# A change to a kernel

A Trainium2 kernel in raw Bass. Each change is traced through the code before it is run; then its result is given, and at the end why.

## The inputs

From the reference program:

~~~python
kernel_name = 'mk_seq_postln_d1_jaxref_r8_1ee367'
_drawn_inputs = setup_inputs
def setup_inputs(seed: int=0):
    np.random.seed(seed)
    _w = jnp.asarray
    def _L0_attn_setup():
        import jax, jax.numpy as jnp
        import numpy as np
        K_FACTOR = 0.5
        key = jax.random.key(seed)
        k1, k2, k3, k4 = jax.random.split(key, 4)
        B, S, H, I = (1, 256, 512, 1376)
        x = jax.random.normal(k1, (B, S, H), dtype=jnp.float32)
        w_gate = jax.random.normal(k2, (I, H), dtype=jnp.float32) * 0.02
        w_up = jax.random.normal(k3, (I, H), dtype=jnp.float32) * 0.02
        w_down = jax.random.normal(k4, (H, I), dtype=jnp.float32) * 0.02
        return {'x': x, 'w_gate': w_gate, 'w_up': w_up, 'w_down': w_down}
    _L0_attn_in = _L0_attn_setup()
    def _L0_ffn_setup():
        import jax, jax.numpy as jnp
        import numpy as np
        HD, M = (512, 1792)
        key = jax.random.key(seed)
        k_x, k_g, k_u, k_d = jax.random.split(key, 4)
        scale = 1.0 / np.sqrt(HD)
        x = jax.random.normal(k_x, (4, 256, HD), dtype=jnp.float16)
        W_gate = jax.random.normal(k_g, (M, HD), dtype=jnp.float16) * jnp.float16(scale)
        W_up = jax.random.normal(k_u, (M, HD), dtype=jnp.float16) * jnp.float16(scale)
        W_down = jax.random.normal(k_d, (HD, M), dtype=jnp.float16) * jnp.float16(1.0 / np.sqrt(M))
        return {'x': x, 'W_gate': W_gate, 'W_up': W_up, 'W_down': W_down}
    _L0_ffn_in = _L0_ffn_setup()
    _d = {'L0_attn_x': _L0_attn_in['x'], 'L0_attn_w_gate': _L0_attn_in['w_gate'], 'L0_attn_w_up': _L0_attn_in['w_up'], 'L0_attn_w_down': _L0_attn_in['w_down'], 'L0_ffn_W_gate': _L0_ffn_in['W_gate'], 'L0_ffn_W_up': _L0_ffn_in['W_up'], 'L0_ffn_W_down': _L0_ffn_in['W_down']}
    _x0 = _d['L0_attn_x']
    _d['L0_attn_x'] = jax.random.normal(jax.random.fold_in(jax.random.key(seed), 1), (4, 256, 512), dtype=_x0.dtype)
    del _x0
    return _d
def setup_inputs(seed=0):
    import zlib
    import numpy as np
    out = dict(_drawn_inputs(seed))
    spreads = {}
    factors = {}
    for name, (base, spread) in spreads.items():
        noise = np.random.default_rng([zlib.crc32(name.encode()), seed]).standard_normal(out[name].shape)
        drawn = base * np.exp(spread * noise) if base else spread * noise
        out[name] = jnp.asarray(drawn.astype(out[name].dtype))
    for name, factor in factors.items():
        out[name] = (out[name] * factor).astype(out[name].dtype)
    return out
~~~

## The kernel

This version passes the check below. Parts that the changes do not touch are left out, as marked.

~~~python
import concourse.bass as bass
from concourse import mybir
from contextlib import ExitStack
def build(nc, x, w_gate, w_up, w_down, v_gate, v_up, v_down, out):
    f32, f32r = mybir.dt.float32, mybir.dt.float32r
    f16, i32, i8 = mybir.dt.float16, mybir.dt.int32, mybir.dt.int8
    ALU, ACT = mybir.AluOpType, mybir.ActivationFunctionType
    P = 128
    HD = x.shape[2]
    TOK = x.shape[0] * x.shape[1]
    NT = TOK // P
    KB = HD // P
    I = w_gate.shape[0]
    IB = -(-I // P)
    IW = [min(P, I - P * b) for b in range(IB)]
    CH = [(c, min(c + 512, I)) for c in range(0, I, 512)]
    NC_ = len(CH)
    GRP = [list(range(4 * g, min(4 * g + 4, IB))) for g in range(NC_)]
    ZERO = I // 2
    M2 = v_gate.shape[0]
    MB = M2 // P
    HALF = TOK // 2
    TH = HALF // P
    UP = 1024.0
    EPS = 1e-5
    START, SLOPE, AIM, NEAR = 0.782, 655.0, ZERO + 8, 7.5
    PASSES = 4
    xf = x.rearrange("b s h -> (b s) h")
    of = out.rearrange("b s h -> (b s) h")
    x2_dram = nc.dram_tensor("x2_scratch", [TOK, HD], f32).ap()
    ctx = ExitStack()
    with ctx:
        base = -(-nc.sbuf_base // 64) * 64
        at = [base]
        def place(name, shape, dt, size, offset=None):
            if offset is None:
                offset = at[0]
                at[0] += -(-size // 32) * 32
            return nc.alloc_sbuf_tensor_at(name, [P] + shape, dt, offset=offset), offset
# ... lines 40 to 64 left out
        ht_lo = [place(f"ht_lo{i}", [4, P], f32r, 2048)[0] for i in range(2)]
# ... lines 66 to 74 left out
        assert at[0] <= nc.sbuf_usable_end, (at[0], nc.sbuf_usable_end)
        ng, _ = place("ng", [MB, HD], f16, 0, A0)
        nu, _ = place("nu", [MB, HD], f16, 0, A0 + MB * HD * 2)
        nd, _ = place("nd", [KB, M2], f16, 0, A0 + 2 * MB * HD * 2)
        vgu, _ = place("vgu", [2 * KB, M2], f16, 0, B0)
        res = [place(f"res{j}", [HD], f32, 0, B0 + 2 * KB * M2 * 2 + j * HD * 4)[0] for j in range(TH)]
        vd, _ = place("vd", [MB, HD], f32r, 0, C0)
        C1 = C0 + MB * HD * 4
        h2_hi = [place(f"h2_hi{i}", [HALF], f32r, 0, C1 + i * 2048)[0] for i in range(2)]
        h2_lo = [place(f"h2_lo{i}", [HALF], f32r, 0, C1 + 4096 + i * 2048)[0] for i in range(2)]
        sg = [place(f"sg{i}", [HALF], f32, 0, XI0 + i * 2048)[0] for i in range(2)]
        h2 = [place(f"h2{i}", [HALF], f32, 0, XT0 + i * 2048)[0] for i in range(2)]
        x2t = [place("x2t_hi", [KB, TOK], f16, 0, N2)[0], place("x2t_lo", [KB, TOK], f16, 0, S0)[0]]
        cols = iter(range(64))
        def col(n=1):
            c = [next(cols) for _ in range(n)]
            return small[:, c[0]:c[-1] + 1]
        half_c, one_c, good, keep, below, cnt, jj, jok = (col() for _ in range(8))
        abs_sum, sign_sum, err, far, step, neg_t, unit, unit2 = (col() for _ in range(8))
# ... lines 94 to 99 left out
        def bank(name):
            return ctx.enter_context(nc.psum_tensor(name, [P, 512], f32))
        gu = [bank(f"gu{i}") for i in range(3)]
        tp = [bank(f"tp{i}") for i in range(3)]
        dn = bank("dn")
        xb = bank("xb")
        g2, u2, t2gu, t2d = gu[0], gu[1], xb, gu[2]
        acc = [tp[0], tp[1], tp[2], dn]
        sem = {}
        def S(name):
            if name not in sem:
                sem[name] = ctx.enter_context(nc.semaphore(name))
            return sem[name]
        CR = {"sel_done": 1, "y_done": 1, "ht_lo": 3, "d_mm": 2, "x2_saved": 16}
        def done(name, n):
            return n + CR.get(name, 0)
        TURNS = NT - 2
        def turns(eng, body):
            with eng.Fori(0, TURNS - 1, 2) as i:
                body(i, 0)
                body(i + 1, 1)
        def prologue():
            n = 5
            for k in range(n):
                yield ("w", k)
            yield ("x", 0)
            yield ("x", 1)
            for kind, t in (("g", 0), ("g", 1), ("u", 0)):
                for c in range(NC_):
                    for k in range(KB):
                        yield ("mm", kind, t, c, k)
                        if n < N_ALL:
                            yield ("w", n)
                            n += 1
            assert n == N_ALL
        def steps2(eng, fn, halfway=lambda: None):
            for q in range(2):
                fn(q, q % 2, 0)
            with eng.Fori(2, MB - 3, 2) as i:
                fn(i, 0, 0)
                fn(i + 1, 1, 0)
            fn(MB - 2, 0, 0)
            fn(MB - 1, 1, 0)
            halfway()
            for q in range(2):
                fn(MB + q, q, 1)
            with eng.Fori(MB + 2, 2 * MB - 3, 2) as i:
                fn(i, 0, 1)
                fn(i + 1, 1, 1)
            fn(2 * MB - 2, 0, 1)
            fn(2 * MB - 1, 1, 1)
        def nat_rows(src, b):
            return src[P * b:P * b + IW[b], :]
        NSLAB = 10
        def slab_view(n):
            return nat[n % 3]
        def prologue_groups():
            for w in range(2):
# ... lines 158 to 162 left out
        GROUPS = list(prologue_groups())
        N_WG, N_WU, N_ALL = IB, 2 * IB, len(GROUPS)
        def slab_of(g):
            return 3 * g[1] + g[2] // 4 if g[0] == "gu" else 6 + g[1]
        last_group_of_slab = {slab_of(g): n for n, g in enumerate(GROUPS)}
        def group_dst(g):
            n = GROUPS.index(g)
            if g[0] == "gu":
                hi, lo = ((wg_hi, wg_lo), (wu_hi, wu_lo))[g[1]]
                b = g[2]
                c = slice(P * b, P * b + IW[b])
                src = tp[n % 3][:, :].rearrange("p (k c) -> p k c", k=KB)[:, :, 0:IW[b]]
                return hi[:, :, c], lo[:, :, c], src
            bl = GRP[g[2]]
            c = slice(P * g[1], P * g[1] + P)
            src = tp[n % 3][:, 0:P * len(bl)].rearrange("p (k c) -> p k c", c=P)
            return wd_hi[:, bl[0]:bl[-1] + 1, c], wd_lo[:, bl[0]:bl[-1] + 1, c], src
        X2T_AT = {0: TH, 1: TH + 1, MB - 2: TH + 2, MB - 1: TH + 3}
        vg_v = v_gate.rearrange("(m p) h -> p m h", p=P)
        vu_v = v_up.rearrange("(m p) h -> p m h", p=P)
        vd_v = v_down.rearrange("(b p) m -> p b m", p=P)
        NG_SPLIT = [0, 2, 7, MB]
        block = ctx.enter_context(nc.Block())
        @block.sync
        def _(eng):
            eng.nop().then_inc(S("x2_saved"), 16)
            for n in range(NSLAB):
                if n >= 3:
                    eng.wait_ge(S("w_tr"), last_group_of_slab[n - 3] + 1)
                dst, s = slab_view(n), S(f"slab{n}")
                if n < 6:
                    src = (w_gate, w_up)[n // 3]
                    bl = GRP[n % 3]
                    full = [b for b in bl if IW[b] == P]
                    eng.dma_start(dst[:, 0:HD * len(full)].rearrange("p (b h) -> p b h", h=HD),
                                  src[P * full[0]:P * full[-1] + P, :].rearrange("(b p) h -> p b h", p=P)
                                  ).then_inc(s, 16)
                    for b in bl[len(full):]:
                        o = HD * (b - bl[0])
                        eng.dma_start(dst[0:IW[b], o:o + HD], nat_rows(src, b)).then_inc(s, 16)
                else:
                    hb = n - NC_ * 2
                    eng.dma_start(dst[:, 0:I], w_down[P * hb:P * hb + P, :]).then_inc(s, 16)
            def load_next(t, p):
                eng.wait_ge(S("x_tr"), t + 1)
                eng.wait_ge(S("x_loaded"), 16 * t + 32)
                eng.dma_start(x_in[p][:, :], xf[bass.ds(t * P + 2 * P, P), :]).then_inc(S("x_loaded"), 16)
            def load_residual(t):
                eng.wait_ge(S("y_done"), t + 1)
                eng.dma_start(x_res[:, :], xf[bass.ds(t * P, P), :]).then_inc(S("xr_loaded"), 16)
            def save_x2(t):
                eng.wait_ge(S("x2_done"), t + 1)
                eng.dma_start(x2_dram[bass.ds(t * P, P), :], x2[:, :]).then_inc(S("x2_saved"), 16)
            def turn(t, p):
                load_next(t, p)
                load_residual(t)
                save_x2(t)
# ... lines 220 to 234 left out
            for half in range(2):
# ... lines 236 to 239 left out
                if half == 0:
                    eng.wait_ge(S("out"), 16 * TH)
                    for j in range(TH):
                        t = TH + j
# ... lines 244 to 294 left out
            def turn(t, p, more=True):
                search_moves(t + 1, range(2, PASSES), 1 - p, True)
                rstd_of(t)
                if more:
                    search_start(t + 2)
                    search_moves(t + 2, range(2), p, True)
# ... lines 301 to 308 left out
        def _(eng):
            def x_hi(t, p):
                eng.wait_ge(S("x_tr"), t + 1)
                eng.activation(xt_hi[p][:, :, :], xb[:, :].rearrange("p (k c) -> p k c", k=KB),
                               ACT.Copy).then_inc(S("xt_hi"), 1)
            def weights_hi(n):
                hi, _, src = group_dst(GROUPS[n])
                eng.wait_ge(S("w_tr"), n + 1)
                eng.activation(hi, src, ACT.Copy).then_inc(S("w_hi"), 1)
            def silu(t, p, c):
                lo, hi = CH[c]
# ... lines 320 to 325 left out
            def count(t, p, n):
                eng.wait_ge(S("thr"), t * (PASSES + 1) + n + 1)
                eng.wait_ge(S("abs_done"), t + 1)
                eng.activation(signs[:, :], a_buf[p][:, :], ACT.Sign, bias=neg_t,
                               accum_out=sign_sum).then_inc(S("counted"), 1)
            def h_hi(t, g, b):
                eng.wait_ge(S("ht_tr"), 3 * t + g + 1)
                eng.wait_ge(S("d_mm"), 3 * t + g + 1)
                w = P * len(GRP[g])
                eng.activation(ht_hi[b][:, 0:len(GRP[g]), :],
                               tp[g][:, 0:w].rearrange("p (k c) -> p k c", c=P),
                               ACT.Copy).then_inc(S("ht_hi"), 1)
            for t in range(2):
                if t:
                    eng.wait_ge(S("x_loaded"), 16 * t)
                eng.dma_start(x_in[t][:, :], xf[P * t:P * t + P, :]).then_inc(S("x_loaded"), 16)
            counts = {("g", 1, 1): (0, 0), ("g", 1, 4): (0, 1), ("g", 1, 7): (0, 2), ("g", 1, 10): (0, 3),
                      ("u", 0, 4): (1, 0), ("u", 0, 8): (1, 1)}
            for e in prologue():
                if e[0] == "w":
                    weights_hi(e[1])
                elif e[0] == "x":
                    x_hi(e[1], e[1])
                else:
                    _, kind, t, c, k = e
                    if kind == "g" and k == KB - 1:
                        silu(t, t, c)
                        if c == NC_ - 1:
                            absolute(t, t)
                    if (kind, t, KB * c + k) in counts:
                        tile, n = counts[kind, t, KB * c + k]
                        count(tile, tile, n)
            h_hi(0, 0, 0)
            def turn(t, p, more=True):
                q = 1 - p
                if more:
                    eng.wait_ge(S("u_mm"), 3 * t + 3)
                    x_hi(t + 2, p)
                h_hi(t, 1, q)
                count(t + 1, q, 2)
                count(t + 1, q, 3)
                h_hi(t, 2, p)
                if more:
                    eng.wait_ge(S("h_done"), 3 * t + 3)
                    for c in range(NC_):
                        silu(t + 2, p, c)
                    absolute(t + 2, p)
                    count(t + 2, p, 0)
                    count(t + 2, p, 1)
                    h_hi(t + 1, 0, q)
            turns(eng, turn)
            turn(NT - 2, 0, more=False)
            def x2t_copy(t):
                eng.wait_ge(S("x2t_tr"), t + 1)
                src = t2gu[:, :].bitcast(f16).rearrange("p (a k c) -> p a k c", a=2, c=P)
                for part in range(2):
                    ins = eng.activation(x2t[part][:, :, P * t:P * t + P], src[:, part], ACT.Copy)
                ins.then_inc(S("x2t_ev"), 1)
            def vgu_copy(m):
                eng.wait_ge(S("vgu_tr"), m + 1)
                src = t2gu[:, :].bitcast(f16).rearrange("p (j c) -> p j c", c=P)
                eng.activation(vgu[:, :, bass.ds(m * P, P)], src, ACT.Copy).then_inc(S("vgu_ev"), 1)
            def gate2(q, p):
                eng.wait_ge(S("g2_mm"), q + 1)
                if not (isinstance(q, int) and q < 2):
                    eng.wait_ge(S("h2_done"), q - 1)
                eng.activation(sg[p][:, :], g2[:, :], ACT.Silu, scale=1.0 / UP).then_inc(S("sg_done"), 1)
            def h2_high(q, p):
                eng.wait_ge(S("h2_done"), q + 1)
                if not (isinstance(q, int) and q < 2):
                    eng.wait_ge(S("dn_mm"), 4 * q - 4)
                eng.activation(h2_hi[p][:, :], h2[p][:, :], ACT.Copy).then_inc(S("h2_hi"), 1)
            eng.wait_ge(S("h_done"), 3 * (NT - 1))
            for t in range(TH):
                x2t_copy(t)
            eng.wait_ge(S("u_mm"), 3 * NT)
            vgu_copy(0)
            gate2(0, 0)
            vgu_copy(1)
            for g in range(NC_):
                h_hi(NT - 1, g, (NT - 1 + g) % 2)
            eng.wait_ge(S("d_mm"), done("d_mm", 3 * NT))
            def step2(q, p, half):
                if not (isinstance(q, int) and q == 0):
                    gate2(q, p)
                if half == 0 and not (isinstance(q, int) and q >= MB - 2):
                    vgu_copy(q + 2)
                if isinstance(q, int) and q in X2T_AT:
                    x2t_copy(X2T_AT[q])
                h2_high(q, p)
            steps2(eng, step2)
        @block.vector
        def _(eng):
            v = nc.vector
            for name, n in CR.items():
                if name in ("sel_done", "y_done", "ht_lo"):
                    eng.nop().then_inc(S(name), n)
            def x_low(t, p):
# ... lines 424 to 426 left out
            def weights_lo(n):
                hi, lo, src = group_dst(GROUPS[n])
                eng.wait_ge(S("w_hi"), n + 1)
                v.tensor_tensor(lo, src, hi, ALU.subtract).then_inc(S("w_lo"), 1)
            def select(t, p, part=None):
                a = a_buf[p]
                if part in (None, 0):
                    eng.wait_ge(S("thr"), t * (PASSES + 1) + PASSES + 1)
                    eng.wait_ge(S("abs_done"), t + 1)
                    v.tensor_scalar(h_buf[:, :], a[:, :], pos_t[p], None, ALU.is_lt, ALU.add, accum_out=cnt)
                    eng.drain()
                if part in (None, 1):
                    v.scalar_tensor_tensor(h_buf[:, :], a[:, :], pos_t[p], a[:, :], ALU.is_lt, ALU.mult)
                    eng.drain()
                if part in (None, 2):
                    v.tensor_scalar(jj, cnt, float(ZERO + 1), None, ALU.subtract)
                    v.max(top[:, 0:8], h_buf[:, :])
                    eng.drain()
                if part in (None, 3):
                    v.tensor_scalar(jok, jj, 14.5, None, ALU.is_le)
                    v.match_replace(h_buf[:, :], top[:, 0:8], h_buf[:, :], -1.0)
                    eng.drain()
                if part in (None, 4):
                    v.max(top[:, 8:16], h_buf[:, :])
                    eng.drain()
                    v.scalar_tensor_tensor(h_buf[:, 0:16], rank[:, 1:17], jj, top[:, :], ALU.is_equal,
                                           ALU.mult, accum_out=keep)
                    v.scalar_tensor_tensor(h_buf[:, 16:32], rank[:, 0:16], jj, top[:, :], ALU.is_equal,
                                           ALU.mult, accum_out=below)
                    eng.drain()
                    v.tensor_scalar(good, keep, below, jok, ALU.is_gt, ALU.mult).then_inc(S("sel_done"), 1)
            def up_times_s(t, p, c):
                lo, hi = CH[c]
                eng.wait_ge(S("u_mm"), 3 * t + c + 1)
                eng.wait_ge(S("abs_done"), t + 1)
                v.tensor_tensor(s_buf[p][:, lo:hi], gu[c][:, 0:hi - lo], s_buf[p][:, lo:hi],
                                ALU.mult).then_inc(S("u_mul"), 1)
            def settle(t, p):
                a, found_f = a_buf[p], found.bitcast(f32)
                eng.wait_ge(S("flag_mm"), t + 1)
                bk = tp[0] if isinstance(t, int) and t == NT - 1 else xb
                v.tensor_copy(n_good[0:1, :], bk[0:1, 0:1]).then_inc(S("flag_read"), 1)
                eng.drain()
                n = eng.value_load(n_good[0:1, :], min_val=0, max_val=P)
                with eng.If(n != P):
                    v.memset(bit.bitcast(f32), 2.0)
                    v.memset(found, 0)
                    eng.drain()
                    with eng.Fori(0, 31):
                        v.tensor_tensor(tried, found, bit, ALU.bitwise_or)
                        eng.drain()
                        v.tensor_scalar(h_buf[:, :], a[:, :], tried.bitcast(f32), None, ALU.is_lt,
                                        ALU.add, accum_out=cnt)
                        eng.drain()
                        v.tensor_scalar(le, cnt, ZERO - 0.5, None, ALU.is_le)
                        eng.drain()
                        v.tensor_scalar(gain, bit, le, None, ALU.mult)
                        eng.drain()
                        v.tensor_tensor(found, found, gain, ALU.bitwise_or)
                        v.tensor_scalar(bit, bit, 1, None, ALU.logical_shift_right)
                        eng.drain()
                    v.tensor_scalar(h_buf[:, :], a[:, :], found_f, None, ALU.is_lt, ALU.add, accum_out=cnt)
                    eng.drain()
                    v.tensor_scalar(tie_m, cnt, -1.0, float(ZERO), ALU.mult, ALU.add)
                    v.tensor_scalar(h_buf[:, :], a[:, :], found_f, None, ALU.is_equal)
                    eng.drain()
                    v.tensor_tensor_scan(h_buf[:, :], h_buf[:, :], h_buf[:, :], 0.0, ALU.add, ALU.max)
                    eng.drain()
                    v.tensor_scalar(h_buf[:, :], h_buf[:, :], tie_m, None, ALU.is_le)
                    eng.drain()
                    v.scalar_tensor_tensor(h_buf[:, :], a[:, :], found_f, h_buf[:, :], ALU.is_equal, ALU.mult)
                    eng.drain()
                    v.scalar_tensor_tensor(a[:, :], h_buf[:, :], -3e38, a[:, :], ALU.mult, ALU.add)
                    v.tensor_copy(keep, found_f)
                    eng.drain()
                with eng.Else():
                    eng.nop()
                eng.drain()
            def hidden(t, p, c):
                lo, hi = CH[c]
                v.scalar_tensor_tensor(h_buf[:, lo:hi], a_buf[p][:, lo:hi], keep, s_buf[p][:, lo:hi],
                                       ALU.is_ge, ALU.mult).then_inc(S("h_done"), 1)
            def h_low(t, g, b):
                eng.wait_ge(S("ht_hi"), 3 * t + g + 1)
                w, n = P * len(GRP[g]), len(GRP[g])
                v.tensor_tensor(ht_lo[b][:, 0:n, :], tp[g][:, 0:w].rearrange("p (k c) -> p k c", c=P),
                                ht_hi[b][:, 0:n, :], ALU.subtract).then_inc(S("ht_lo"), 1)
            def norm(t):
                eng.wait_ge(S("d_mm"), done("d_mm", 3 * t + 3))
                eng.wait_ge(S("xr_loaded"), 16 * t + 16)
                eng.wait_ge(S("x2_saved"), 16 * t + 16)
                v.tensor_tensor(x2[:, :], dn[:, :], x_res[:, :], ALU.add).then_inc(S("y_done"), 1)
                eng.drain()
                v.bn_stats(stats, x2[:, :])
                eng.drain()
                v.bn_aggr(mv, stats)
                eng.drain()
                v.tensor_scalar(var_e, mv[:, 1:2], EPS, None, ALU.add).then_inc(S("var_done"), 1)
                eng.wait_ge(S("rstd"), t + 1)
                v.tensor_scalar(x2[:, :], x2[:, :], mv[:, 0:1], rstd, ALU.subtract, ALU.mult
                                ).then_inc(S("x2_done"), 1)
                eng.drain()
                hi = x16[:, bass.ds(t * 2 * HD, HD)]
                lo = x16[:, bass.ds(t * 2 * HD + HD, HD)]
                v.tensor_scalar(hi, x2[:, :], UP, None, ALU.mult)
                eng.drain()
                v.scalar_tensor_tensor(lo, x2[:, :], UP, hi, ALU.mult, ALU.subtract).then_inc(S("x16"), 1)
            parts = {("u", 0, k): n for n, k in enumerate((0, 2, 4, 6, 8))}
            for e in prologue():
                if e == ("mm", "u", 0, 0, 0):
                    eng.wait_ge(S("consts"), 1)
                if e[0] == "w":
                    weights_lo(e[1])
                elif e[0] == "x":
                    x_low(e[1], e[1])
                else:
                    _, kind, t, c, k = e
                    if (kind, t, KB * c + k) in parts:
                        select(0, 0, parts[kind, t, KB * c + k])
                    if kind == "u" and k == KB - 1:
                        up_times_s(0, 0, c)
            settle(0, 0)
# ... lines 549 to 552 left out
            def turn(t, p, more=True):
                q = 1 - p
                if more:
                    x_low(t + 2, p)
                h_low(t, 1, q)
                h_low(t, 2, p)
                select(t + 1, q)
                if more:
                    norm(t)
                up_times_s(t + 1, q, 0)
                if more:
                    settle(t + 1, q)
                    hidden(t + 1, q, 0)
                up_times_s(t + 1, q, 1)
                if more:
                    eng.drain()
                    hidden(t + 1, q, 1)
                    h_low(t + 1, 0, q)
                up_times_s(t + 1, q, 2)
                if more:
                    eng.drain()
                    hidden(t + 1, q, 2)
            turns(eng, turn)
            turn(NT - 2, 0, more=False)
            settle(NT - 1, 1)
            for c in range(NC_):
                hidden(NT - 1, 1, c)
            norm(NT - 2)
            def vd_copy(m):
                eng.wait_ge(S("vd_tr"), m + 1)
                v.tensor_copy(vd[:, bass.ds(m, 1), :].rearrange("p a c -> p (a c)"),
                              t2d[:, 0:HD // 2].bitcast(f16)).then_inc(S("vd_ev"), 1)
            def h2_mul(q, p):
                eng.wait_ge(S("sg_done"), q + 1)
                eng.wait_ge(S("u2_mm"), q + 1)
                if not (isinstance(q, int) and q < 2):
                    eng.wait_ge(S("h2_hi"), q - 1)
                v.scalar_tensor_tensor(h2[p][:, :], u2[:, :], 1.0 / UP, sg[p][:, :], ALU.mult,
                                       ALU.mult).then_inc(S("h2_done"), 1)
            def h2_low(q, p):
                eng.wait_ge(S("h2_hi"), q + 1)
                v.tensor_tensor(h2_lo[p][:, :], h2[p][:, :], h2_hi[p][:, :],
                                ALU.subtract).then_inc(S("h2_lo"), 1)
            h2_mul(0, 0)
            for g in range(NC_):
                h_low(NT - 1, g, (NT - 1 + g) % 2)
            norm(NT - 1)
            def step2(q, p, half):
                at_ = q if isinstance(q, int) else None
                if half == 0:
                    vd_copy(q)
                if at_ != 0:
                    h2_mul(q, p)
                h2_low(q, p)
                if at_ in (MB, MB + 1):
                    for j in ((0, 1), (2, 3))[at_ - MB]:
                        statistics(j)
                    if at_ == MB + 1:
                        for j in range(TH):
                            normalise(0, j)
            def residual(half, j):
                n = 4 * MB + 0 if half == 0 else 8 * MB
                eng.wait_ge(S("dn_mm"), n - TH + j + 1 if half == 0 else n - 2 * TH + 2 * (j + 1))
                if j == 0:
                    eng.wait_ge(S("res"), 16 * TH * (half + 1))
                v.tensor_tensor(res[j][:, :], acc[j][:, :], res[j][:, :], ALU.add).then_inc(S("y2_done"), 1)
            def statistics(j):
                eng.drain()
                v.bn_stats(stats2, res[j][:, :])
                eng.drain()
                v.bn_aggr(mv2[j], stats2)
                eng.drain()
                v.tensor_scalar(var_e2[:, j:j + 1], mv2[j][:, 1:2], EPS, None, ALU.add
                                ).then_inc(S("var2_done"), 1)
            def normalise(half, j):
                eng.wait_ge(S("rstd2"), TH * half + j + 1)
                v.tensor_scalar(res[j][:, :], res[j][:, :], mv2[j][:, 0:1], rstd2[:, j:j + 1],
                                ALU.subtract, ALU.mult).then_inc(S("o_done"), 1)
            steps2(eng, step2, halfway=lambda: [residual(0, j) for j in range(TH)])
            for j in range(TH):
                residual(1, j)
                statistics(j)
                if j:
                    normalise(1, j - 1)
            normalise(1, TH - 1)
        @block.tensor
        def _(eng):
            eng.nop().then_inc(S("d_mm"), CR["d_mm"])
            def x_transpose(t, p):
                eng.wait_ge(S("x_loaded"), 16 * t + 16)
                if isinstance(t, int) and t < 2:
                    if t:
                        eng.wait_ge(S("xt_lo"), t)
                else:
                    eng.wait_ge(S("flag_read"), t - 1)
                for k in range(KB):
                    ins = eng.transpose(xb[:, P * k:P * k + P], x_in[p][:, P * k:P * k + P], ident[:, :])
                ins.then_inc(S("x_tr"), 1)
            def weights_transpose(n):
                g = GROUPS[n]
                s = slab_of(g)
                src, bk = slab_view(s), tp[n % 3]
                eng.wait_ge(S(f"slab{s}"), 32 if s < 6 and s % 3 == 2 else 16)
                if n >= 3:
                    eng.wait_ge(S("w_lo"), n - 2)
                if g[0] == "gu":
                    b = g[2]
                    o, w = HD * (b % 4), IW[b]
                    for k in range(KB):
                        ins = eng.transpose(bk[:, P * k:P * k + w], src[0:w, o + P * k:o + P * k + P],
                                            ident[0:w, 0:w])
                else:
                    for k, b in enumerate(GRP[g[2]]):
                        ins = eng.transpose(bk[0:IW[b], P * k:P * k + P], src[:, P * b:P * b + IW[b]],
                                            ident[:, :])
# ... lines 668 to 703 left out
            def up(t, p, c):
                for k in range(KB):
                    up_block(t, p, c, k)
            def count_good(t, bk):
                eng.wait_ge(S("sel_done"), done("sel_done", t + 1))
                eng.matmul(bk[0:1, 0:1], good, one_c, start=True, stop=True).then_inc(S("flag_mm"), 1)
            def h_transpose(t, g):
                eng.wait_ge(S("h_done"), 3 * t + g + 1)
                eng.wait_ge(S("ht_lo"), 3 * t + g + 1)
                for k, b in enumerate(GRP[g]):
                    ins = eng.transpose(tp[g][0:IW[b], P * k:P * k + P], h_buf[:, P * b:P * b + IW[b]],
                                        ident[:, :])
                ins.then_inc(S("ht_tr"), 1)
            def down(t, g, b_):
                eng.wait_ge(S("ht_lo"), done("ht_lo", 3 * t + g + 1))
                if g == 0:
                    eng.wait_ge(S("y_done"), t + 1)
                for k, b in enumerate(GRP[g]):
                    w = IW[b]
                    hi, lo = ht_hi[b_][0:w, k, :], ht_lo[b_][0:w, k, :]
                    eng.matmul(dn[:, :], hi, wd_hi[0:w, b, :], start=(b == 0), stop=False)
                    eng.matmul(dn[:, :], hi, wd_lo[0:w, b, :], start=False, stop=False)
                    ins = eng.matmul(dn[:, :], lo, wd_hi[0:w, b, :], start=False, stop=(b == IB - 1))
                ins.then_inc(S("d_mm"), 1)
# ... lines 728 to 739 left out
            def turn(t, p, more=True):
                q = 1 - p
                if more:
                    x_transpose(t + 2, p)
                h_transpose(t, 1)
                down(t, 0, p)
                h_transpose(t, 2)
                down(t, 1, q)
                down(t, 2, p)
                if more:
                    gate(t + 2, p)
                    up(t + 1, q, 0)
                    count_good(t + 1, xb)
                    up(t + 1, q, 1)
                    h_transpose(t + 1, 0)
                    up(t + 1, q, 2)
            turns(eng, turn)
            turn(NT - 2, 0, more=False)
            def x2t_transpose(t):
                eng.wait_ge(S("x16"), t + 1)
                if t:
                    eng.wait_ge(S("x2t_ev"), t)
                bk = t2gu[:, :].bitcast(f16)
                for j in range(2 * KB):
                    ins = eng.transpose(bk[:, P * j:P * j + P],
                                        x16[:, t * 2 * HD + P * j:t * 2 * HD + P * j + P], ident16[:, :])
                ins.then_inc(S("x2t_tr"), 1)
            def vgu_transpose(m):
                if not (isinstance(m, int) and m == 0):
                    eng.wait_ge(S("vgu_ev"), m)
                bk = t2gu[:, :].bitcast(f16)
                for w, src in enumerate((ng, nu)):
                    for k in range(KB):
                        o = (w * KB + k) * P
                        ins = eng.transpose(bk[:, o:o + P],
                                            src[:, bass.ds(m, 1), P * k:P * k + P].rearrange("p a c -> p (a c)"),
                                            ident16[:, :])
                ins.then_inc(S("vgu_tr"), 1)
            def vd_transpose(m):
                if not (isinstance(m, int) and m == 0):
                    eng.wait_ge(S("vd_ev"), m)
                bk = t2d[:, :].bitcast(f16)
                for hb in range(KB):
                    ins = eng.transpose(bk[:, P * hb:P * hb + P], nd[:, hb, bass.ds(m * P, P)], ident16[:, :])
                ins.then_inc(S("vd_tr"), 1)
            def gate_up2(q, m, half):
                tok = slice(half * HALF, half * HALF + HALF)
                for w, bk in enumerate((g2, u2)):
                    if not (isinstance(q, int) and q == 0):
                        eng.wait_ge(S(("sg_done", "h2_done")[w]), q)
                    for k in range(KB):
                        for part in range(2):
                            ins = eng.matmul(bk[:, :], vgu[:, w * KB + k, bass.ds(m * P, P)],
                                             x2t[part][:, k, tok], start=(k + part == 0),
                                             stop=(k == KB - 1 and part == 1))
                    ins.then_inc(S(("g2_mm", "u2_mm")[w]), 1)
            def down2(q, m, p, j, first, last):
                if first and q:
                    eng.wait_ge(S("y2_done"), j + 1)
                c = slice(P * j, P * j + P)
                rhs = vd[:, bass.ds(m, 1), :].rearrange("p a c -> p (a c)")
                eng.matmul(acc[j][:, :], h2_hi[p][:, c], rhs, start=first, stop=False)
                eng.matmul(acc[j][:, :], h2_lo[p][:, c], rhs, start=False, stop=last
                           ).then_inc(S("dn_mm"), 1)
            T = NT - 1
            for c in range(NC_):
                up(T, 1, c)
                x2t_transpose(c)
            x2t_transpose(TH - 1)
            eng.wait_ge(S("n2_0"), 32)
            eng.wait_ge(S("x2t_ev"), TH)
            vgu_transpose(0)
            count_good(T, tp[0])
            eng.wait_ge(S("vgu_ev"), 1)
            eng.wait_ge(S("u_mul"), 3 * NT)
            gate_up2(0, 0, 0)
            vgu_transpose(1)
            eng.wait_ge(S("flag_read"), NT)
            h_transpose(T, 0)
            h_transpose(T, 1)
            down(T, 0, 1)
            h_transpose(T, 2)
            down(T, 1, 0)
            down(T, 2, 1)
            eng.wait_ge(S("n2_1"), 32)
            eng.wait_ge(S("nd"), 16)
            def step2(q, p, half):
                m = q - half * MB
                at_ = q if isinstance(q, int) else None
                if half == 0 and not (at_ is not None and at_ >= MB - 2):
                    if at_ is not None and at_ - 1 in X2T_AT:
                        eng.wait_ge(S("x2t_ev"), X2T_AT[at_ - 1] + 1)
                    vgu_transpose(q + 2)
                if half == 0:
                    vd_transpose(q)
                if at_ in X2T_AT:
                    eng.wait_ge(S("vgu_ev"), min(at_ + 3, MB))
                    x2t_transpose(X2T_AT[at_])
                if at_ == MB - 1:
                    eng.wait_ge(S("x2t_ev"), NT)
                    gate_up2(q + 1, 0, 1)
                elif at_ != 2 * MB - 1:
                    if half == 0:
                        eng.wait_ge(S("vgu_ev"), q + 2)
                    gate_up2(q + 1, m + 1, half)
                if half == 0:
                    eng.wait_ge(S("vd_ev"), q + 1)
                if at_ == 2 * MB - 2:
                    return
                eng.wait_ge(S("h2_lo"), q + 1)
                for j in range(TH):
                    if at_ == 2 * MB - 1:
                        down2(q - 1, m - 1, 1 - p, j, False, False)
                    if at_ == 0 and j == TH - 1:
                        eng.wait_ge(S("y_done"), done("y_done", NT))
                    down2(q, m, p, j, at_ in (0, MB), at_ in (MB - 1, 2 * MB - 1))
                if at_ == 1:
                    eng.wait_ge(S("n2_2"), 32)
                    eng.wait_ge(S("x2t_ev"), TH + 2)
            steps2(eng, step2)
_INS = ['L0_attn_x', 'L0_attn_w_gate', 'L0_attn_w_up', 'L0_attn_w_down',
        'L0_ffn_W_gate', 'L0_ffn_W_up', 'L0_ffn_W_down']
_OUTS = [((4, 256, 512), 'float32')]
def kernel(**inputs):
    import numpy as _np
    import concourse.bacc as _bacc
    from concourse import mybir as _mybir
    from concourse.bass_utils import run_bass_kernel_spmd as _run
    nc = _bacc.Bacc("TRN2", target_bir_lowering=False, num_devices=1)
    arrays, args = {}, []
    for name in _INS:
        a = _np.ascontiguousarray(inputs[name])
        arrays[f"in_{name}_dram"] = a
        args.append(nc.dram_tensor(f"in_{name}_dram", a.shape, _mybir.dt.from_np(a.dtype), kind="ExternalInput").ap())
    for i, (shape, dtype) in enumerate(_OUTS):
        dt = _mybir.dt.from_np(_np.dtype(dtype))
        args.append(nc.dram_tensor(f"out_{i}_dram", shape, dt, kind="ExternalOutput").ap())
# ... lines 877 to 880 left out
~~~

## The check

Each version is built for the chip and then run in the instruction-level simulator with its race detector on. The run must end, and the outputs must be finite and agree with the reference within bounds. A version can fail by a data race, a semaphore race, a deadlock, NaN or inf, wrong values, a read of memory that it has not written, or a refusal by the build. The simulator fills memory that was never written with NaN and refuses most reads of bytes that still belong to an earlier tile. The race detector takes semaphore waits and drains, with what follows from them, as order. Queue order serves between TensorE's matmuls and transposes, except in the row-tile case below; on another engine it does not order a compute instruction's write after an earlier compute instruction's read, whatever the distance. It also counts as data races, when nothing orders them, two engines on one PSUM bank and 32-partition quadrant, reads included; two matmuls from different row tiles of one tiling mode into one bank and quadrant; and two Pool instructions in which different Q7 cores both read or both write the same 16 partitions, the cores being counted from each operand's start partition. A wait on an engine's compute instruction covers its earlier compute instructions. Most reads of SBUF or PSUM bytes last written under another tensor's name are refused, padding included.

## Change 1, to the kernel above

~~~diff
--- before.py
+++ after.py
@@ -21,6 +21,7 @@
     MB = M2 // P
     HALF = TOK // 2
     TH = HALF // P
+    LAST = 2 * MB - 4
     UP = 1024.0
     EPS = 1e-5
     START, SLOPE, AIM, NEAR = 0.782, 655.0, ZERO + 8, 7.5
@@ -80,8 +81,8 @@
         res = [place(f"res{j}", [HD], f32, 0, B0 + 2 * KB * M2 * 2 + j * HD * 4)[0] for j in range(TH)]
         vd, _ = place("vd", [MB, HD], f32r, 0, C0)
         C1 = C0 + MB * HD * 4
-        h2_hi = [place(f"h2_hi{i}", [HALF], f32r, 0, C1 + i * 2048)[0] for i in range(2)]
-        h2_lo = [place(f"h2_lo{i}", [HALF], f32r, 0, C1 + 4096 + i * 2048)[0] for i in range(2)]
+        h2_hi = [place(f"h2_hi{i}", [HALF], f32r, 0, C1 + i * 2048)[0] for i in range(4)]
+        h2_lo = [place(f"h2_lo{i}", [HALF], f32r, 0, C1 + 8192 + i * 2048)[0] for i in range(4)]
         sg = [place(f"sg{i}", [HALF], f32, 0, XI0 + i * 2048)[0] for i in range(2)]
         h2 = [place(f"h2{i}", [HALF], f32, 0, XT0 + i * 2048)[0] for i in range(2)]
         x2t = [place("x2t_hi", [KB, TOK], f16, 0, N2)[0], place("x2t_lo", [KB, TOK], f16, 0, S0)[0]]
@@ -105,6 +106,8 @@
         xb = bank("xb")
         g2, u2, t2gu, t2d = gu[0], gu[1], xb, gu[2]
         acc = [tp[0], tp[1], tp[2], dn]
+        def x2t_bank(t):
+            return tp[1 + t % 2] if t < 4 else t2gu
         sem = {}
         def S(name):
             if name not in sem:
@@ -143,11 +146,11 @@
             halfway()
             for q in range(2):
                 fn(MB + q, q, 1)
-            with eng.Fori(MB + 2, 2 * MB - 3, 2) as i:
+            with eng.Fori(MB + 2, LAST - 1, 2) as i:
                 fn(i, 0, 1)
                 fn(i + 1, 1, 1)
-            fn(2 * MB - 2, 0, 1)
-            fn(2 * MB - 1, 1, 1)
+            for q in range(LAST, 2 * MB):
+                fn(q, q % 2, 1)
         def nat_rows(src, b):
             return src[P * b:P * b + IW[b], :]
         NSLAB = 10
@@ -177,7 +180,9 @@
             c = slice(P * g[1], P * g[1] + P)
             src = tp[n % 3][:, 0:P * len(bl)].rearrange("p (k c) -> p k c", c=P)
             return wd_hi[:, bl[0]:bl[-1] + 1, c], wd_lo[:, bl[0]:bl[-1] + 1, c], src
-        X2T_AT = {0: TH, 1: TH + 1, MB - 2: TH + 2, MB - 1: TH + 3}
+        def slot(q, p):
+            return q - LAST if isinstance(q, int) and q >= LAST else p
+        X2T_AT = {0: (TH,), 1: (TH + 1,), MB - 2: (TH + 2, TH + 3)}
         vg_v = v_gate.rearrange("(m p) h -> p m h", p=P)
         vu_v = v_up.rearrange("(m p) h -> p m h", p=P)
         vd_v = v_down.rearrange("(b p) m -> p b m", p=P)
@@ -194,6 +199,11 @@
                     src = (w_gate, w_up)[n // 3]
                     bl = GRP[n % 3]
                     full = [b for b in bl if IW[b] == P]
+                    if n == 0:
+                        eng.dma_start(dst[:, 0:HD], nat_rows(src, 0)).then_inc(S("first"), 16)
+                        eng.dma_start(dst[:, HD:4 * HD].rearrange("p (b h) -> p b h", h=HD),
+                                      src[P:4 * P, :].rearrange("(b p) h -> p b h", p=P)).then_inc(s, 16)
+                        continue
                     eng.dma_start(dst[:, 0:HD * len(full)].rearrange("p (b h) -> p b h", h=HD),
                                   src[P * full[0]:P * full[-1] + P, :].rearrange("(b p) h -> p b h", p=P)
                                   ).then_inc(s, 16)
@@ -336,10 +346,8 @@
                                tp[g][:, 0:w].rearrange("p (k c) -> p k c", c=P),
                                ACT.Copy).then_inc(S("ht_hi"), 1)
             for t in range(2):
-                if t:
-                    eng.wait_ge(S("x_loaded"), 16 * t)
                 eng.dma_start(x_in[t][:, :], xf[P * t:P * t + P, :]).then_inc(S("x_loaded"), 16)
-            counts = {("g", 1, 1): (0, 0), ("g", 1, 4): (0, 1), ("g", 1, 7): (0, 2), ("g", 1, 10): (0, 3),
+            counts = {("g", 1, 1): (0, 0), ("g", 1, 3): (0, 1), ("g", 1, 6): (0, 2), ("g", 1, 8): (0, 3),
                       ("u", 0, 4): (1, 0), ("u", 0, 8): (1, 1)}
             for e in prologue():
                 if e[0] == "w":
@@ -363,8 +371,8 @@
                     x_hi(t + 2, p)
                 h_hi(t, 1, q)
                 count(t + 1, q, 2)
+                h_hi(t, 2, p)
                 count(t + 1, q, 3)
-                h_hi(t, 2, p)
                 if more:
                     eng.wait_ge(S("h_done"), 3 * t + 3)
                     for c in range(NC_):
@@ -377,7 +385,7 @@
             turn(NT - 2, 0, more=False)
             def x2t_copy(t):
                 eng.wait_ge(S("x2t_tr"), t + 1)
-                src = t2gu[:, :].bitcast(f16).rearrange("p (a k c) -> p a k c", a=2, c=P)
+                src = x2t_bank(t)[:, :].bitcast(f16).rearrange("p (a k c) -> p a k c", a=2, c=P)
                 for part in range(2):
                     ins = eng.activation(x2t[part][:, :, P * t:P * t + P], src[:, part], ACT.Copy)
                 ins.then_inc(S("x2t_ev"), 1)
@@ -392,14 +400,15 @@
                 eng.activation(sg[p][:, :], g2[:, :], ACT.Silu, scale=1.0 / UP).then_inc(S("sg_done"), 1)
             def h2_high(q, p):
                 eng.wait_ge(S("h2_done"), q + 1)
-                if not (isinstance(q, int) and q < 2):
+                if not (isinstance(q, int) and (q < 2 or q >= LAST + 2)):
                     eng.wait_ge(S("dn_mm"), 4 * q - 4)
-                eng.activation(h2_hi[p][:, :], h2[p][:, :], ACT.Copy).then_inc(S("h2_hi"), 1)
+                eng.activation(h2_hi[slot(q, p)][:, :], h2[p][:, :], ACT.Copy).then_inc(S("h2_hi"), 1)
             eng.wait_ge(S("h_done"), 3 * (NT - 1))
-            for t in range(TH):
+            for t in range(TH - 1):
                 x2t_copy(t)
             eng.wait_ge(S("u_mm"), 3 * NT)
             vgu_copy(0)
+            x2t_copy(TH - 1)
             gate2(0, 0)
             vgu_copy(1)
             for g in range(NC_):
@@ -411,7 +420,8 @@
                 if half == 0 and not (isinstance(q, int) and q >= MB - 2):
                     vgu_copy(q + 2)
                 if isinstance(q, int) and q in X2T_AT:
-                    x2t_copy(X2T_AT[q])
+                    for t in X2T_AT[q]:
+                        x2t_copy(t)
                 h2_high(q, p)
             steps2(eng, step2)
         @block.vector
@@ -511,7 +521,7 @@
                 w, n = P * len(GRP[g]), len(GRP[g])
                 v.tensor_tensor(ht_lo[b][:, 0:n, :], tp[g][:, 0:w].rearrange("p (k c) -> p k c", c=P),
                                 ht_hi[b][:, 0:n, :], ALU.subtract).then_inc(S("ht_lo"), 1)
-            def norm(t):
+            def residual_norm(t):
                 eng.wait_ge(S("d_mm"), done("d_mm", 3 * t + 3))
                 eng.wait_ge(S("xr_loaded"), 16 * t + 16)
                 eng.wait_ge(S("x2_saved"), 16 * t + 16)
@@ -522,6 +532,7 @@
                 v.bn_aggr(mv, stats)
                 eng.drain()
                 v.tensor_scalar(var_e, mv[:, 1:2], EPS, None, ALU.add).then_inc(S("var_done"), 1)
+            def norm(t):
                 eng.wait_ge(S("rstd"), t + 1)
                 v.tensor_scalar(x2[:, :], x2[:, :], mv[:, 0:1], rstd, ALU.subtract, ALU.mult
                                 ).then_inc(S("x2_done"), 1)
@@ -531,9 +542,9 @@
                 v.tensor_scalar(hi, x2[:, :], UP, None, ALU.mult)
                 eng.drain()
                 v.scalar_tensor_tensor(lo, x2[:, :], UP, hi, ALU.mult, ALU.subtract).then_inc(S("x16"), 1)
-            parts = {("u", 0, k): n for n, k in enumerate((0, 2, 4, 6, 8))}
+            parts = {("g", 1, 9): 0, ("g", 1, 11): 1, ("u", 0, 1): 2, ("u", 0, 3): 3, ("u", 0, 5): 4}
             for e in prologue():
-                if e == ("mm", "u", 0, 0, 0):
+                if e == ("mm", "g", 1, 0, 0):
                     eng.wait_ge(S("consts"), 1)
                 if e[0] == "w":
                     weights_lo(e[1])
@@ -558,7 +569,7 @@
                 h_low(t, 2, p)
                 select(t + 1, q)
                 if more:
-                    norm(t)
+                    residual_norm(t)
                 up_times_s(t + 1, q, 0)
                 if more:
                     settle(t + 1, q)
@@ -572,11 +583,13 @@
                 if more:
                     eng.drain()
                     hidden(t + 1, q, 2)
+                    norm(t)
             turns(eng, turn)
             turn(NT - 2, 0, more=False)
             settle(NT - 1, 1)
             for c in range(NC_):
                 hidden(NT - 1, 1, c)
+            residual_norm(NT - 2)
             norm(NT - 2)
             def vd_copy(m):
                 eng.wait_ge(S("vd_tr"), m + 1)
@@ -591,11 +604,13 @@
                                        ALU.mult).then_inc(S("h2_done"), 1)
             def h2_low(q, p):
                 eng.wait_ge(S("h2_hi"), q + 1)
-                v.tensor_tensor(h2_lo[p][:, :], h2[p][:, :], h2_hi[p][:, :],
+                n = slot(q, p)
+                v.tensor_tensor(h2_lo[n][:, :], h2[p][:, :], h2_hi[n][:, :],
                                 ALU.subtract).then_inc(S("h2_lo"), 1)
             h2_mul(0, 0)
             for g in range(NC_):
                 h_low(NT - 1, g, (NT - 1 + g) % 2)
+            residual_norm(NT - 1)
             norm(NT - 1)
             def step2(q, p, half):
                 at_ = q if isinstance(q, int) else None
@@ -611,8 +626,11 @@
                         for j in range(TH):
                             normalise(0, j)
             def residual(half, j):
-                n = 4 * MB + 0 if half == 0 else 8 * MB
-                eng.wait_ge(S("dn_mm"), n - TH + j + 1 if half == 0 else n - 2 * TH + 2 * (j + 1))
+                if half == 0:
+                    n = TH * MB - TH + j + 1
+                else:
+                    n = TH * LAST + (7, 8, 12, 16)[j]
+                eng.wait_ge(S("dn_mm"), n)
                 if j == 0:
                     eng.wait_ge(S("res"), 16 * TH * (half + 1))
                 v.tensor_tensor(res[j][:, :], acc[j][:, :], res[j][:, :], ALU.add).then_inc(S("y2_done"), 1)
@@ -639,11 +657,12 @@
         def _(eng):
             eng.nop().then_inc(S("d_mm"), CR["d_mm"])
             def x_transpose(t, p):
-                eng.wait_ge(S("x_loaded"), 16 * t + 16)
                 if isinstance(t, int) and t < 2:
+                    eng.wait_ge(S("x_loaded"), 32)
                     if t:
                         eng.wait_ge(S("xt_lo"), t)
                 else:
+                    eng.wait_ge(S("x_loaded"), 16 * t + 16)
                     eng.wait_ge(S("flag_read"), t - 1)
                 for k in range(KB):
                     ins = eng.transpose(xb[:, P * k:P * k + P], x_in[p][:, P * k:P * k + P], ident[:, :])
@@ -652,7 +671,10 @@
                 g = GROUPS[n]
                 s = slab_of(g)
                 src, bk = slab_view(s), tp[n % 3]
-                eng.wait_ge(S(f"slab{s}"), 32 if s < 6 and s % 3 == 2 else 16)
+                if n == 0:
+                    eng.wait_ge(S("first"), 16)
+                else:
+                    eng.wait_ge(S(f"slab{s}"), 32 if s < 6 and s % 3 == 2 else 16)
                 if n >= 3:
                     eng.wait_ge(S("w_lo"), n - 2)
                 if g[0] == "gu":
@@ -757,9 +779,11 @@
             turn(NT - 2, 0, more=False)
             def x2t_transpose(t):
                 eng.wait_ge(S("x16"), t + 1)
-                if t:
-                    eng.wait_ge(S("x2t_ev"), t)
-                bk = t2gu[:, :].bitcast(f16)
+                if t < 2:
+                    eng.wait_ge(S("ht_lo"), done("ht_lo", 3 * (NT - 2) + 2 + t))
+                if t >= 2:
+                    eng.wait_ge(S("x2t_ev"), t - 1)
+                bk = x2t_bank(t)[:, :].bitcast(f16)
                 for j in range(2 * KB):
                     ins = eng.transpose(bk[:, P * j:P * j + P],
                                         x16[:, t * 2 * HD + P * j:t * 2 * HD + P * j + P], ident16[:, :])
@@ -805,16 +829,16 @@
             for c in range(NC_):
                 up(T, 1, c)
                 x2t_transpose(c)
+            eng.wait_ge(S("n2_0"), 32)
+            vgu_transpose(0)
             x2t_transpose(TH - 1)
-            eng.wait_ge(S("n2_0"), 32)
-            eng.wait_ge(S("x2t_ev"), TH)
-            vgu_transpose(0)
             count_good(T, tp[0])
             eng.wait_ge(S("vgu_ev"), 1)
             eng.wait_ge(S("u_mul"), 3 * NT)
             gate_up2(0, 0, 0)
             vgu_transpose(1)
             eng.wait_ge(S("flag_read"), NT)
+            eng.wait_ge(S("x2t_ev"), TH)
             h_transpose(T, 0)
             h_transpose(T, 1)
             down(T, 0, 1)
@@ -827,14 +851,14 @@
                 m = q - half * MB
                 at_ = q if isinstance(q, int) else None
                 if half == 0 and not (at_ is not None and at_ >= MB - 2):
-                    if at_ is not None and at_ - 1 in X2T_AT:
-                        eng.wait_ge(S("x2t_ev"), X2T_AT[at_ - 1] + 1)
+                    if at_ == 1:
+                        eng.wait_ge(S("x2t_ev"), TH + 1)
                     vgu_transpose(q + 2)
                 if half == 0:
                     vd_transpose(q)
-                if at_ in X2T_AT:
-                    eng.wait_ge(S("vgu_ev"), min(at_ + 3, MB))
-                    x2t_transpose(X2T_AT[at_])
+                if at_ == MB - 2:
+                    eng.wait_ge(S("vgu_ev"), MB)
+                    x2t_transpose(X2T_AT[at_][0])
                 if at_ == MB - 1:
                     eng.wait_ge(S("x2t_ev"), NT)
                     gate_up2(q + 1, 0, 1)
@@ -842,17 +866,29 @@
                     if half == 0:
                         eng.wait_ge(S("vgu_ev"), q + 2)
                     gate_up2(q + 1, m + 1, half)
+                if at_ in X2T_AT:
+                    t = X2T_AT[at_][-1]
+                    if t < NT - 1:
+                        eng.wait_ge(S("vgu_ev"), at_ + 3)
+                    else:
+                        eng.wait_ge(S("x2t_ev"), NT - 1)
+                    x2t_transpose(t)
                 if half == 0:
                     eng.wait_ge(S("vd_ev"), q + 1)
-                if at_ == 2 * MB - 2:
+                if at_ is not None and at_ >= LAST:
+                    if at_ == 2 * MB - 1:
+                        order = [(b, j) for b in range(LAST, at_) for j in range(2)]
+                        order += [(at_, 0), (at_, 1)]
+                        order += [(b, j) for j in range(2, TH) for b in range(LAST, at_ + 1)]
+                        for b, j in order:
+                            eng.wait_ge(S("h2_lo"), b + 1)
+                            down2(b, b - MB, b - LAST, j, False, b == at_)
                     return
                 eng.wait_ge(S("h2_lo"), q + 1)
                 for j in range(TH):
-                    if at_ == 2 * MB - 1:
-                        down2(q - 1, m - 1, 1 - p, j, False, False)
                     if at_ == 0 and j == TH - 1:
                         eng.wait_ge(S("y_done"), done("y_done", NT))
-                    down2(q, m, p, j, at_ in (0, MB), at_ in (MB - 1, 2 * MB - 1))
+                    down2(q, m, p, j, at_ in (0, MB), at_ == MB - 1)
                 if at_ == 1:
                     eng.wait_ge(S("n2_2"), 32)
                     eng.wait_ge(S("x2t_ev"), TH + 2)
~~~

### Trace

1. The diff's hunks, in order.
 - Adds `LAST = 2*MB-4`.
 - `h2_hi` and `h2_lo` go from 2 to 4 slots; lo moves to C1+8192.
 - `x2t_bank`: tp[1]/tp[2] for t<4, else xb.
 - `steps2`: loop ends at LAST, last four steps unrolled.
 - `slot`; `X2T_AT` becomes tuples.
 - Slab 0 load split, new semaphore `first`.
 - ACT drops its `x_loaded` wait; count positions move; `h_hi(t,2)` goes before count 3.
 - `x2t_copy` reads the new bank; `h2_high` uses slots and drops a wait for q>=LAST+2; `x2t_copy(TH-1)` moves behind `vgu_copy(0)`.
 - `norm` is split; select parts and the `consts` wait move earlier.
 - `h2_low` uses slots; `residual` gets new counts.
 - PE: `x_transpose` waits 32; group 0 waits `first`; `x2t_transpose` waits change; the tail is reordered and the `x2t_ev >= TH` wait moves; step2 x2t order and the final down2 order change.

2. Constants: NT=8, KB=4, MB=14, TH=4, LAST=24, NC_=3, HALF=512. The second half runs 14, 15, then `Fori(16, 23, 2)` with i=16,18,20,22, then 24 to 27. All 14 steps run once.

3. Do four h2 slots fit? vd takes 28672 bytes, then 8192+8192, ending at C0+45056. What lies at C0 is in the left-out lines; wd_hi and wd_lo together would be 2·11·512·4 = 45056, which fits exactly if that is the region. Not decidable further from the printed lines.

4. Slot reuse. `h2_high(24)` writes slot 0, last read by down2 of q=22; its wait is dn_mm >= 92 = 4·23, covering it. q=25 waits 96, covering q=23. Slots 2 and 3 are fresh at 26 and 27. `h2_low` follows `h2_hi`, so the lo slots inherit this.

5. PE does not wait `h2_lo` in steps 24 to 26. Does `h2_mul(26)` then overwrite h2[0] while `h2_low(24)` still reads it? `h2_mul(26)` waits u2_mm >= 27, from `gate_up2(26)`, which waits `h2_done >= 26`, that is `h2_mul(25)`, queued behind `h2_low(24)` on Vector. A wait on an engine's compute instruction covers its earlier compute ones. Ordered; q=27 likewise through h2_done 27.

6. Final down2 order. dn_mm stands at 96 after q=23. Positions 1–6 are b=24,25,26 with j=0,1; 7 is (27,0); 8 is (27,1); 9–12 are j=2; 13–16 are j=3. `(7, 8, 12, 16)[j]` matches the last matmul into each bank, and later matmuls go to other banks. The total is 112.

7. Slab 0 and x. Group 0 needs rows 0–127 and waits `first` 16; groups 1 to 3 wait slab0 16, from the single remaining DMA. The order inside `prologue_groups` is left out, but it starts at w=0. Both x DMAs raise x_loaded together, and PE waits 32 for either, so no partial sum can satisfy it; Sync's first use is also 32.

8. Select and counts. count 3 of tile 0 is at ("g",1,8) on ACT, and part 0 of select is at ("g",1,9) on Vector. For that count ACT needs from Vector only `x_low` and `weights_lo` results from earlier events, so no cycle shows in the printed lines; the search is left out.

9. `norm` split. `residual_norm(t)` writes x2, mv, var_e; `norm(t)` uses them at the end of the same turn, before `residual_norm(t+1)`. `save_x2` waits x2_done, raised in `norm`. Drains lie between, and the rstd wait remains.

10. x2t banks. `x2t_transpose(0)` writes tp[1] after ht_lo 20(+3), which is `h_low(6,1)`; t=1 waits 21(+3), `h_low(6,2)`, the reader of tp[2]. t=2 waits x2t_ev 1 and t=3 waits 2: the previous user of each bank has been copied. `vgu_transpose(0)` now writes xb first; the last xb reader, `settle(6)`, precedes `hidden(6,1)`, which `h_transpose(6,1)` awaited. Closed.

11. The tail around copy 3. ACT runs `x2t_copy` 0, 1, 2, then `eng.wait_ge(S("u_mm"), 3 * NT)`, `vgu_copy(0)`, `x2t_copy(TH - 1)`, `gate2(0, 0)`. PE runs `vgu_transpose(0)`, `x2t_transpose(TH - 1)`, `count_good(T, tp[0])`, `eng.wait_ge(S("vgu_ev"), 1)`, `eng.wait_ge(S("u_mul"), 3 * NT)`, `gate_up2(0, 0, 0)`, and only afterwards `eng.wait_ge(S("x2t_ev"), TH)`. Which columns does the gate matmul read? `tok = slice(0, 512)`, so `x2t[part][:, k, tok]` takes columns 0 to 511 for every k. `x2t_copy(3)` writes columns 384 to 511 of both parts.

12. Is there any other wait that orders copy 3 before that matmul?
 - `vgu_ev >= 1` is raised by `vgu_copy(0)`, which covers copies 0 to 2 ahead of it, not copy 3 behind it.
 - `x2t_transpose(3)` waits x2t_ev >= 2.
 - `u_mul >= 24` comes from `up_times_s(7, 1, 2)` on Vector, which waits u_mm and abs_done; `select(7)` ahead of it waits thr and abs_done. ACT raises or feeds those before copy 3.
 - `count_good` waits sel_done, again Vector without copy 3.
 - `gate_up2` with q=0 skips its own sg_done/h2_done wait.

 So x2t_ev reaches 4 with nothing on PE waiting for it before the read. The Trainium skill's architecture page says engines run in parallel and are ordered only through semaphores, so ACT's write and PE's read of columns 384–511 are unordered.

13. How does it show? In time, `u_mul` 24 sits behind several 1376-wide Vector passes, so copy 3 may well have landed when the matmul starts, and values may be right in that run. If the n2_0 load is late, the matmul could start straight after `vgu_copy(0)` and meet bytes not yet written as x2t. The missing order holds in both cases.

14. Remaining places. Step 0: `x2t_transpose(4)` to xb after vgu_ev 3; step 1 waits x2t_ev 5 before `vgu_transpose(3)`; step 1's end waits 6. Step 12: x2t 6 after vgu_ev 14, x2t 7 after x2t_ev 7; ACT copies 6 and 7 before `h2_high(12)`. No cycle. `h_transpose(7,1)` into tp[1] follows x2t_ev 4.

15. Weighing: the one fault found is the unordered pair `x2t_copy(3)` write against `gate_up2(0,0,0)` read, present on every schedule. A refused read of stale bytes is only possible on some timings. The forecast is a data race report.

Verdict before the run: it fails with a data race (chance of passing: 4 in 100).

### Result

The version read memory that it had not written, or went out of bounds.

~~~text
RuntimeError: Attempt to read data for sbuf tensor x2t_hi_104 (id: 61) accessed memory that's potentially conflicting with
  - nat2_82 (line 40, 
~~~

## Trying a fix

Steps 11 and 12 found it. `x2t_hi_104` is the tensor that `gate_up2(0, 0, 0)` reads before `x2t_copy(3)` fills its last columns; `nat2_82` likely names the slab buffer still owning those bytes at N2. The message is cut there.

~~~diff
--- before.py
+++ after.py
@@ -836,8 +836,8 @@
             eng.wait_ge(S("vgu_ev"), 1)
             eng.wait_ge(S("u_mul"), 3 * NT)
+            eng.wait_ge(S("x2t_ev"), TH)
             gate_up2(0, 0, 0)
             vgu_transpose(1)
             eng.wait_ge(S("flag_read"), NT)
-            eng.wait_ge(S("x2t_ev"), TH)
             h_transpose(T, 0)
             h_transpose(T, 1)
~~~

The wait for four copies now precedes the first gate matmul and still precedes `h_transpose(T, 1)`. Its fourth increment needs only `u_mm` 24, `vgu_tr` 1 and `x2t_tr` 4, all raised earlier by the tensor queue, so no cycle appears. No count or space changes. The remaining risk is a fault hidden behind the early stop, above all the four h2 slots whose region is left out. Chance of passing: 86 in 100.

The patched version passed the check.

The run confirms that the moved wait ends the refused read; the patched version was not run on a chip. It cures the fault, adding no wait but giving up the overlap of `x2t_copy(3)` with `gate_up2(0, 0, 0)`. "fills its last columns" means 384 to 511 of 1024. The forecast's "needs only" omits `h_done` 21, which `h_transpose(6, 2)` already awaited. Owner of N2: a guess at left-out lines, marked likely.

## Why change 1 failed

Each column must be written as `x2t_hi` before it is read; the check's own rule on bytes last written under another name decides this. Before the change, `x2t_ev` at `TH` stood ahead of `vgu_transpose(0)` and covered all four copies. The Trainium skill's architecture page has engines synchronise only through semaphores, so on a chip nothing orders the pair either, and the matmul can take old slab bytes as activations.

The trace in hindsight. Steps 11 and 12 hold and decide the case. Step 13 says "copy 3 may well have landed when the matmul starts", which was a guess at timing. Step 15 sets a refused read aside as "only possible on some timings", true in itself, and forecasts a data race report, which the run did not give.

The printed `place("x2t_hi", [KB, TOK], f16, 0, N2)` lays the tensor at a given offset over earlier memory, and copy 3 is the first write of its columns under that name. A matmul ahead of that copy is therefore a refused read, met while the run goes on. Copy 3 sits behind `vgu_copy(0)` on ScalarE, while the matmul's `vgu_ev` 1 is met before it. That the copy was late is shown by the run, not by any count in the trace.

Step 10 closed bank reuse only; it did not ask who first writes the columns.

To carry over. When a wait is moved behind a reader and the awaited copy is the first write under a tensor's name in overlaid SBUF, check whether the reader can run first: where it does, the check can stop at a refused read of old bytes instead of reporting a data race.
